# A change to a kernel

A Trainium2 kernel in raw Bass. Each change is traced through the code before it is run; then its result is given, and at the end why.

## The inputs

From the reference program:

~~~python
kernel_name = 'mk_prb_d1_jaxref_r4_610d8c'
~~~

The reference program's inputs, by name, type and shape:

~~~text
L0_attn_x: float32 [1, 2048, 512]
L0_attn_Wq: float32 [512, 512]
L0_attn_Wkv: float32 [512, 256]
L0_attn_Wo: float32 [512, 512]
L0_attn_bo: float32 [512]
L0_ffn_gate_W_packed: int32 [4096, 256]
L0_ffn_gate_scales: float32 [4096, 16]
L0_ffn_up_W_packed: int32 [4096, 256]
L0_ffn_up_scales: float32 [4096, 16]
L0_ffn_down_W_packed: int32 [512, 2048]
L0_ffn_down_scales: float32 [512, 128]
~~~

## The kernel

This version passes the check below. Parts that the changes do not touch are left out, as marked.

~~~python
import math
from contextlib import ExitStack
import numpy as np
import concourse.bass as bass
from concourse import mybir
F32 = mybir.dt.float32
F32R = mybir.dt.float32r
F16 = mybir.dt.float16
BF16 = mybir.dt.bfloat16
I32 = mybir.dt.int32
ALU = mybir.AluOpType
ACT = mybir.ActivationFunctionType
AX = mybir.AxisListType
RMAX = bass.bass_isa.ReduceOp.max
P = 128
T, C = 2048, 512
HEADS, KVH, HD = 16, 4, 32
REP = HEADS // KVH
# ... lines 19 to 21 left out
KT = C // P
CH = 512
NCH = T // CH
TPC = CH // P
NT = T // P
GROUP = 2 * P
NG = MLP // GROUP
WORDS = GROUP * C // 2 // P
SB = WORDS * 2 // BLOCK
assert NG == HEADS
K_FIRST = 3 * 16 * NCH
AUG = 8
NB = 2
XS = 2.0 ** 4
WS = 2.0 ** 8
# ... lines 37 to 42 stand in the diff
GELU_A = 0.044715
SLOTS = 48
PV_LAG = 3
# ... lines 46 to 57 left out
BLOCKS = score_blocks()
# ... lines 59 to 66 left out
assert sum(MAX_PER_SLOT) == NMAX
# ... lines 68 to 70 left out
BLOCKS_BY_TURN = [sum(s <= turn for s in SCORE_SLOTS) for turn in TURN_MAX_AT]
# ... lines 72 to 77 left out
assert max(VALUES_AT) < SLOTS
# ... lines 79 to 82 left out
TURN_W_AT = {31: (0, 0), 32: (0, 1), 36: (1, 0), 37: (1, 1), 41: (2, 0), 42: (2, 1)}
ROW_SUMS_AT = 14
ADD_PARTS_AT, NORMALISE_AT, BIAS_AT = (19, 23), 36, 11
# ... lines 86 to 91 stand in the diff
TURN_FIRST_AT = {(3, 0): 0, (3, 2): 1}
def ffn_pieces():
    out = []
# ... lines 95 to 99 left out
PIECES = ffn_pieces()
assert len(PIECES) == SLOTS
def build(nc, x, Wq, Wkv, Wo, bo, packed, scales, augq, augk, out):
    x_d = x.rearrange("b t c -> (b t) c")
    out_d = out.rearrange("b t c -> (b t) c")
    q_s = nc.dram_tensor("q_parts", [2, HEADS * HD, T], F32, kind="Internal").ap()
    k_s = nc.dram_tensor("k_parts", [2, KVH * HD, T], F32, kind="Internal").ap()
    v_s = nc.dram_tensor("v_parts", [KVH, P, NT, 4 * HD], F16, kind="Internal").ap()
    aug_s = nc.dram_tensor("aug_rows", [HEADS * AUG, T], F32, kind="Internal").ap()
    l_s = nc.dram_tensor("l_parts", [2, LPARTS, T], F32, kind="Internal").ap()
    r_s = nc.dram_tensor("l_recips", [2, T], F32, kind="Internal").ap()
    o_s = nc.dram_tensor("o_heads", [2, HEADS, HD, T], F16, kind="Internal").ap()
    os_s = nc.dram_tensor("column_scales", [2, C], F32, kind="Internal").ap()
    w_s = nc.dram_tensor("wo_tops", [P], F32, kind="Internal").ap()
    with ExitStack() as ctx:
        def sb(name, shape, dt, c=ctx):
            return c.enter_context(nc.sbuf_tensor(name, shape, dt))
        def sem(name):
            return ctx.enter_context(nc.semaphore(name))
        xh = sb("xh", [P, KT, T], F16)
        xl = sb("xl", [P, KT, T], F16)
        acc = sb("acc", [P, NT, C], F32)
        ident = sb("ident", [P, P], F32)
# ... lines 123 to 146 left out
        os_out = sem("os_out")
        with ExitStack() as work:
# ... lines 149 to 153 left out
            wh = [tile(f"wh{b}", [P, 3, 2, C], F16) for b in range(2)]
            wl = [tile(f"wl{b}", [P, 3, 2, C], F16) for b in range(2)]
            cur = [tile(f"cur{b}", [P, 6], F32) for b in range(2)]
            qst = tile("qst", [P, NCH, CH], F32R)
            kst = [tile(f"kst{b}", [P, T], F32R) for b in range(2)]
            vst = tile("vst", [P, NT, 4 * HD], F16)
# ... lines 160 to 163 left out
            p_out = [sem(f"p_out{j}") for j in range(1 + KVH)]
            v_out = sem("v_out")
# ... lines 166 to 175 left out
def output_steps(nc, e, onh, onl, rb):
# ... lines 177 to 196 left out
    def spread_recips(sp, h):
# ... lines 198 to 200 left out
        sp.dma_start(rb[:], r_s[h % 2].rearrange("(c o t) -> c o t", o=1, t=CH).broadcast_to([NCH, HD, CH])
# ... lines 202 to 215 left out
    def output_hi(act, h):
# ... lines 217 to 219 left out
        nc.scalar.activation(onh[:], o3[h % 2][:, 0, :], ACT.Copy).then_inc(ohi_done, 1)
    def output_lo(pool, h):
# ... lines 222 to 224 left out
        nc.gpsimd.tensor_tensor(onl[:], o3[h % 2][:, 0, :], onh[:], ALU.subtract).then_inc(olo_done, 1)
    return load_sums, row_sums, store_recips, spread_recips, add_parts, normalise, output_hi, output_lo
def weight_steps(nc, e, banks):
    packed, ident, sc = e["packed"], e["ident"], e["sc"]
    raw, dec, wf, wh, wl, cur = (e[n] for n in ("raw", "dec", "wf", "wh", "wl", "cur"))
# ... lines 230 to 263 left out
    def turn_weights(pe, m, a, before, maxima):
# ... lines 265 to 269 left out
        for k in range(KT):
            at = a * C + k * P if m < 2 else k * GROUP + a * P
            mm = nc.tensor.transpose(banks[a][:, k * P:(k + 1) * P], wf[:, at:at + P], ident[:])
        mm.then_inc(wturn_done, 1)
    def weights_hi(act, m, a, before, b):
# ... lines 275 to 277 left out
        nc.scalar.activation(wh[b][:, m, a, :], banks[a][:], ACT.Copy,
                             scale=1.0 if m < 2 else cur[b][:, 4 + a:5 + a]).then_inc(wh_done, 1)
    def weights_lo(dve, m, a, before, b):
        dve.wait_ge(wh_done, before * 6 + 2 * m + a + 1)
# ... lines 282 to 287 stand in the diff
    xh, xl, acc, ident, mask_ts, mask_st, sc, tab, oscale, vscale, oback, os_s, os_done, os_out = (
        e[n] for n in ("xh", "xl", "acc", "ident", "mask_ts", "mask_st", "sc", "tab", "oscale", "vscale",
                       "oback", "os_s", "os_done", "os_out"))
    dec, wf, wh, wl, cur, qst, kst, vst, o3 = (
        e[n] for n in ("dec", "wf", "wh", "wl", "cur", "qst", "kst", "vst", "o3"))
    k_in, q_in, p_out, v_out, cur_done = (e[n] for n in ("k_in", "q_in", "p_out", "v_out", "cur_done"))
    with ExitStack() as ctx:
        def sb(name, shape, dt):
            return ctx.enter_context(nc.sbuf_tensor(name, shape, dt))
        def sem(name):
            return ctx.enter_context(nc.semaphore(name))
        xin = [acc[:, i * TPC:(i + 1) * TPC, :] for i in range(2)]
        wqn = acc[:, 2 * TPC:2 * TPC + KT, :]
        sraw = [acc[:, 2 * TPC + KT + m, :] for m in range(3)]
        augs = acc[:, 2 * TPC:2 * TPC + KT, :].rearrange("p k n -> p (k n)")
        augk_in = [t.rearrange("p (c n) -> p c n", n=CH) for t in (dec[:].rearrange("p a w -> p (a w)").bitcast(F32), wf[:])]
        wkv = xl[:, :, (NCH - 1) * CH:].bitcast(F32)
        xt = [[sb(f"xt{part}{i}", [P, KT, CH], F32R) for i in range(2)] for part in range(2)]
        wq = [sb(f"wq{part}", [P, KT, C], F32R) for part in range(2)]
        vst_too = sb("vst_too", [P, NT, 4 * HD], F16)
        wkvs = [t[:].rearrange("p t n -> p (t n)").bitcast(F32R).rearrange("p (k n) -> p k n", k=KT) for t in (vst, vst_too)]
# ... lines 309 to 315 stand in the diff
            at = small[:, used[0]:used[0] + size]
            used[0] += size
            return at.rearrange("p (a b) -> p a b", a=dims[0]) if len(dims) == 2 else at
        stats, mv = table(TPC, 6), table(TPC, 2)
        ve, sd, rs, nt_ = (table(TPC) for _ in range(4))
        big = [table(2 * NG if m < 2 else KT) for m in range(3)]
# ... lines 322 to 336 stand in the diff
        q_lo = sem("q_lo")
        sc_in = sem("sc_in")
# ... lines 339 to 349 left out
        xn_done = sem("xn_done")
        xn_rest = sem("xn_rest")
        turned = sem("turned")
        xthi_done = sem("xthi_done")
        xtlo_done = sem("xtlo_done")
        rs_done = sem("rs_done")
        xh_done = sem("xh_done")
        xl_done = sem("xl_done")
# ... lines 358 to 365 left out
        cleared = sem("cleared")
# ... lines 367 to 373 left out
        os_copied = sem("os_copied")
        NPROJ = 1 + KVH
# ... lines 376 to 378 left out
        load_raw, decode_step, turn_weights, weights_hi, weights_lo = weight_steps(nc, e, w_ps)
        QSCALE = float(np.float32(1 / np.sqrt(np.float32(HD))))
        def as_given(w):
            return w.rearrange("p (r g d) -> p g r d", r=REP, g=KVH)
        def by_heads(w):
            return w.rearrange("p (g r d) -> p g r d", r=REP, g=KVH)
        def wait_stored(eng, n):
            eng.wait_ge(p_out[n % NPROJ], 32 * (n // NPROJ + 1))
        with nc.Block() as block:
            @block.sync
            def _(sp):
                def load_x(c):
                    if c >= 2:
                        sp.wait_ge(turned, KT * (c - 1))
                    sp.dma_start(xin[c % 2], x_d[c * CH:(c + 1) * CH, :].rearrange("(j p) h -> p j h", p=P)
                                 ).then_inc(x_in[c % 2], 16)
                def first_head(c):
                    cols = slice(c * CH, (c + 1) * CH)
                    wait_stored(sp, NPROJ * c)
                    for part, at in ((0, HD), (0, 2 * HD), (1, 3 * HD)):
                        sp.dma_start(kst[0][at:at + HD, cols].bitcast(F32), k_s[part, 0:HD, cols]).then_inc(k_in[0], 16)
                    wait_stored(sp, NPROJ * c + 1)
                    sp.dma_start(qst[0:AUG, c, :].bitcast(F32), aug_s[0:AUG, cols]).then_inc(q_in[c], 16)
                    for part, at in ((0, HD), (1, 2 * HD), (0, 3 * HD)):
                        sp.dma_start(qst[at:at + HD, c, :].bitcast(F32), q_s[part, 0:HD, cols]).then_inc(q_in[c], 16)
                def store_v(c):
# ... lines 405 to 419 stand in the diff
                                 scales[m].rearrange("(t p) b -> p t b", p=P)).then_inc(sc_in, 16)
                sp.dma_start(sraw[2].rearrange("p (k b) -> p k b", k=KT),
# ... lines 422 to 426 left out
                for c in range(NCH):
                    cols = slice(c * CH, (c + 1) * CH)
                    if c + 2 < NCH:
                        load_x(c + 2)
                    for j in range(NPROJ):
                        n = NPROJ * c + j
                        dst = k_s if j == 0 else q_s
                        rows = slice(0, P) if j == 0 else slice((j - 1) * P, j * P)
                        sp.wait_ge(part_lo, n + 1)
                        sp.dma_start(dst[0, rows, cols], ph[n % 2].bitcast(F32)).then_inc(p_out[j], 16)
                        sp.dma_start(dst[1, rows, cols], pl[n % 2].bitcast(F32)).then_inc(p_out[j], 16)
                        if c and j == 1:
                            store_v(c - 1)
# ... lines 440 to 442 left out
                        if (c, j) == (1, 2):
                            sp.wait_ge(aug_out, 16)
                            sp.wait_ge(cleared, CLEARED)
                            first_head(0)
# ... lines 447 to 455 stand in the diff
                    pool.wait_ge(rs_done, c + 1)
                    for j in range(POOL_TILES, TPC):
                        last = nc.gpsimd.tensor_scalar(xin[c % 2][:, j, :], xin[c % 2][:, j, :], mv[:, j, 0:1],
                                                       rs[:, j:j + 1], ALU.subtract, ALU.mult)
                    last.then_inc(xn_rest, 1)
                nc.gpsimd.memset(ident[:], 0.0).then_inc(pool_step, 1)
# ... lines 462 to 464 left out
                nc.gpsimd.affine_select(out=ident[:], in_=ident[:], compare_op=ALU.not_equal, fill=1.0, base=0,
                                        pattern=[[-1, P]], channel_multiplier=1).then_inc(ident_done, 1)
                nc.gpsimd.affine_select(out=mask_ts[:], in_=mask_ts[:], compare_op=ALU.is_ge, fill=-1e30, base=0,
# ... lines 468 to 478 stand in the diff
                    pool.wait_ge(q_hi, k + 1)
                    nc.gpsimd.tensor_tensor(by_heads(wq[1][:, k, :]), as_given(wqn[:, k, :]),
# ... lines 481 to 486 stand in the diff
                    for c in range(NCH):
                        nc.gpsimd.tensor_scalar(kst[b][0:AUG, c * CH:(c + 1) * CH], augk_in[c // 2][0:AUG, c % 2], 1.0,
# ... lines 489 to 498 left out
            @block.tensor
            def _(pe):
# ... lines 501 to 511 stand in the diff
                    mm.then_inc(turned, 1)
                def project(c, j):
                    n = NPROJ * c + j
# ... lines 515 to 520 stand in the diff
                                                  start=(k == 0 and q == 0), stop=(k == KT - 1 and q == 2))
                    mm.then_inc(projected, 1)
                def project_v(c):
                    if c >= 1:
                        pe.wait_ge(v_lo, c)
                    for k in range(KT):
                        for q, (wpart, xpart) in enumerate(TERMS):
                            mm = nc.tensor.matmul(vps[:], wkvs[wpart][:, k, KVH * HD:], xt[xpart][c % 2][:, k, :],
                                                  start=(k == 0 and q == 0), stop=(k == KT - 1 and q == 2))
                    mm.then_inc(v_sum, 1)
                def turn_v(c):
                    pe.wait_ge(vsum_done, c + 1)
                    for j in range(TPC):
# ... lines 534 to 544 stand in the diff
                            pe.wait_ge(q_lo, KT)
# ... lines 546 to 553 stand in the diff
                    project_v(c)
                    if c == NCH - 1:
                        pe.wait_ge(os_done, 1)
                        pe.wait_ge(xl_done, KT * NCH)
                        nc.tensor.transpose(turn[0][0:2 * KT, 0:P], oboth, ident[:]).then_inc(os_turned, 1)
# ... lines 559 to 562 left out
            def _(act):
# ... lines 564 to 566 left out
                def turned_hi(c, k):
                    n = KT * c + k
                    if k == 0 and c >= 2:
                        act.wait_ge(v_sum, c - 1)
                    act.wait_ge(turned, n + 1)
                    nc.scalar.activation(xt[0][c % 2][:, k, :], turn[n % 2][:], ACT.Copy).then_inc(xthi_done, 1)
                    nc.scalar.activation(xh[:, k, c * CH:(c + 1) * CH], turn[n % 2][:], ACT.Copy, scale=XS
                                         ).then_inc(xh_done, 1)
                def values_hi(c):
                    act.wait_ge(v_turned, c + 1)
                    if c == 0:
                        act.wait_ge(vscale_done, 1)
                    if c >= 1:
                        act.wait_ge(v_out, 16 * KVH * c)
# ... lines 581 to 592 stand in the diff
                        n = NPROJ * c + j
                        act.wait_ge(projected, n + 1)
                        if n >= 2:
                            wait_stored(act, n - 2)
                        nc.scalar.activation(ph[n % 2], proj[n % 2][:], ACT.Copy, scale=QSCALE if j else 1.0
# ... lines 598 to 605 stand in the diff
                            for a in range(2):
                                weights_hi(act, TURN_FIRST_AT[c, j], a, 0, 0)
                    act.wait_ge(v_sum, c + 1)
                    if c >= 1:
                        act.wait_ge(v_turned, c)
                    nc.scalar.activation(vsum, vps[:], ACT.Copy).then_inc(vsum_done, 1)
                act.wait_ge(os_turned, 1)
                nc.scalar.activation(orows[0:2 * KT], turn[0][0:2 * KT, 0:P], ACT.Copy).then_inc(os_copied, 1)
# ... lines 614 to 617 left out
            def _(dve):
# ... lines 619 to 622 left out
                    dve.wait_ge(dve_step, steps[0])
                def layer_norm(c):
                    statistics(c)
# ... lines 626 to 637 stand in the diff
                        last = nc.vector.bn_aggr(mv[:, j, :], stats[:, j, :])
                    last.then_inc(stats_done, 1)
                def deviations(c):
                    xc = xin[c % 2]
# ... lines 642 to 650 left out
                    link(nc.vector.tensor_scalar(nt_, nt_, -0.5, 1.5, ALU.mult, ALU.add))
                    nc.vector.tensor_tensor(rs, rs, nt_, ALU.mult).then_inc(rs_done, 1)
                    dve.wait_ge(rs_done, c + 1)
# ... lines 654 to 660 stand in the diff
                    link(nc.vector.scalar_tensor_tensor(dst, idst, -1.0, dst, ALU.mult, ALU.max))
                    link(nc.vector.tensor_scalar(dst, dst, 1 / LIM, LIM, ALU.max, ALU.min))
                    link(nc.vector.tensor_scalar(dst.bitcast(I32), dst.bitcast(I32), 0x7F800000, None, ALU.bitwise_and))
                    link(nc.vector.tensor_scalar(idst.bitcast(I32), dst.bitcast(I32), -1.0, float(254 << 23),
                                                 ALU.mult, ALU.add))
                def row_scales(m):
                    dve.wait_ge(sc_in, 48)
                    if m < 2:
                        src = sraw[m].rearrange("p (t b) -> p t b", b=C // BLOCK)
                        powers(src, big[m], inv[m])
                        link(nc.vector.scalar_tensor_tensor(
                            sc[m][:].rearrange("p g (a b) -> p (g a) b", a=2), src, NIB * WS,
                            inv[m].unsqueeze(2).broadcast_to([P, 2 * NG, C // BLOCK]), ALU.mult, ALU.mult))
# ... lines 674 to 681 left out
                def scale_tables():
                    rows = big[0].rearrange("p (g a) -> p g a", a=2)
                    link(nc.vector.tensor_scalar(tab[:, :, 0:2], rows, float(np.sqrt(GELU_A)) / (XS * WS), None, ALU.mult))
                    link(nc.vector.tensor_scalar(tab[:, :, 2:4], rows, GELU_C / (XS * WS), None, ALU.mult))
# ... lines 686 to 693 left out
                    link(nc.vector.tensor_copy(oboth[:, 0:KT], oscale[:]))
                    nc.vector.tensor_scalar(oboth[:, KT:].bitcast(I32), oscale[:].bitcast(I32), -1.0, float(254 << 23),
                                            ALU.mult, ALU.add).then_inc(os_done, 1)
                    nc.vector.tensor_copy(cur[0][:], tab[:, 0, :]).then_inc(cur_done, 1)
                def turned_lo(c, k):
                    n = KT * c + k
                    dve.wait_ge(xh_done, n + 1)
                    nc.vector.tensor_tensor(xt[1][c % 2][:, k, :], turn[n % 2][:], xt[0][c % 2][:, k, :].bitcast(F32),
                                            ALU.subtract).then_inc(xtlo_done, 1)
                    nc.vector.scalar_tensor_tensor(xl[:, k, c * CH:(c + 1) * CH], turn[n % 2][:], XS,
                                                   xh[:, k, c * CH:(c + 1) * CH], ALU.mult, ALU.subtract
                                                   ).then_inc(xl_done, 1)
                def values_lo(c):
                    dve.wait_ge(v_hi, c + 1)
                    nc.vector.scalar_tensor_tensor(
                        vt[:, :, :, 2, :].rearrange("p j g d -> p (j g) d"), vps[:].rearrange("p (n d) -> p n d", d=HD),
                        vscale[:, 0:1], vt[:, :, :, 0, :].rearrange("p j g d -> p (j g) d"), ALU.mult, ALU.subtract
# ... lines 711 to 717 stand in the diff
                    nc.vector.tensor_reduce(vtop, vmost, AX.X, ALU.max).then_inc(vtop_done, 1)
                def value_scale():
                    dve.wait_ge(vall_done, 1)
                    link(nc.vector.tensor_scalar(vall, vall, 1 / LIM, LIM, ALU.max, ALU.min))
                    link(nc.vector.tensor_scalar(vall.bitcast(I32), vall.bitcast(I32), 0x7F800000, None, ALU.bitwise_and))
                    link(nc.vector.tensor_scalar(vscale[:].bitcast(I32), vall.bitcast(I32), -1.0, float(254 << 23),
                                                 ALU.mult, ALU.add))
                    link(nc.vector.tensor_scalar(vscale[:], vscale[:], VS, None, ALU.mult))
# ... lines 726 to 735 stand in the diff
                        dve.wait_ge(part_hi, n + 1)
                        if n >= 2:
                            wait_stored(dve, n - 2)
                        nc.vector.scalar_tensor_tensor(pl[n % 2], proj[n % 2][:], QSCALE if j else 1.0,
                                                       ph[n % 2].bitcast(F32), ALU.mult, ALU.subtract
# ... lines 741 to 748 stand in the diff
                            deviations(c + 2)
                        if (c, j) in TURN_FIRST_AT:
# ... lines 751 to 764 left out
def main_loop(nc, e):
    q_s, k_s, v_s, aug_s, o_s, l_s, os_s, w_s = (
        e[n] for n in ("q_s", "k_s", "v_s", "aug_s", "o_s", "l_s", "os_s", "w_s"))
    x_d, out_d, bo, raw, dec, wf, sc = (e[n] for n in ("x_d", "out_d", "bo", "raw", "dec", "wf", "sc"))
    xh, xl, acc, ident, mask_ts, mask_st, tab, oback = (
        e[n] for n in ("xh", "xl", "acc", "ident", "mask_ts", "mask_st", "tab", "oback"))
    wh, wl, cur, qst, kst, vst, o3 = (
        e[n] for n in ("wh", "wl", "cur", "qst", "kst", "vst", "o3"))
    Wo, o_out, l_out, on_out, on_done, ohi_done, olo_done, os_out = (
        e[n] for n in ("Wo", "o_out", "l_out", "on_out", "on_done", "ohi_done", "olo_done", "os_out"))
    k_in, v_in, q_in, p_out, v_out, cur_done, wf_done, wturn_done, wl_done = (
        e[n] for n in ("k_in", "v_in", "q_in", "p_out", "v_out", "cur_done", "wf_done", "wturn_done", "wl_done"))
    with ExitStack() as ctx:
# ... lines 778 to 781 left out
        def sem(name):
            return ctx.enter_context(nc.semaphore(name))
# ... lines 784 to 801 left out
        lraw = sb("lraw", [3 * HD, CH], F32)
# ... lines 803 to 809 left out
        wo = [halves[g // 2][:, g % 2, :] for g in range(KVH)]
        woh, wol = (t[0][:, 0:2].rearrange("p m a n -> p (m a) n") for t in (wl, wh))
        freed = [t[:].rearrange("p k t -> p (k t)") for t in (xh, xl)]
        quarters = [freed[0][:, k * T:(k + 1) * T].rearrange("p (g n) -> p g n", g=KVH) for k in range(4)]
        early = [kst[0][:].bitcast(F16)[:, k * T:(k + 1) * T].rearrange("p (g n) -> p g n", g=KVH) for k in range(2)]
        whole = {0: early, 2: quarters[0:2], 3: quarters[2:4]}
        pairs = ([t[0][:, 2] for t in (wh, wl)], [t[:].bitcast(F16).rearrange("p (g n) -> p g n", g=2) for t in raw[0:2]])
# ... lines 817 to 820 left out
        wmost, wleast, wtop, wbest, wscale, yback = (
            sc[0][:, k, 0:width] for k, width in enumerate((KVH, KVH, 1, 1, 1, 1)))
# ... lines 823 to 871 left out
        y_read = sem("y_read")
        out_done = sem("out_done")
# ... lines 874 to 879 stand in the diff
            cols = slice(c * CH, (c + 1) * CH)
            for part in range(2):
# ... lines 882 to 885 left out
        def load_rest(eng, c):
            cols = slice(c * CH, (c + 1) * CH)
            for part in range(2):
                eng.dma_start(out_part(part, c, FULL)[0:(REP - 1) * HD], o_s[part, FULL * REP:LAST, :, cols]
                              .rearrange("r d t -> (r d) t")).then_inc(o_in[c], 16)
        def load_last(eng, part, src):
            for c in range(NCH):
                eng.dma_start(out_part(part, c, KVH - 1)[(REP - 1) * HD:], src[c * HD:(c + 1) * HD, :]
                              ).then_inc(last_in[c], 16)
        def load_x(eng, c):
            tiles = TPC // len(xr[c])
            for k, part in enumerate(xr[c]):
                at = c * CH + k * tiles * P
                eng.dma_start(part, x_d[at:at + tiles * P, :].rearrange("(j p) h -> p j h", p=P)).then_inc(x_back[c], 16)
# ... lines 900 to 910 left out
        with nc.Block() as block:
            @block.sync
            def _(sp):
                def load_k(i, b):
                    for part, at in ((0, HD), (0, 2 * HD), (1, 3 * HD)):
                        sp.dma_start(kst[b][at:at + HD, :].bitcast(F32), k_s[part, bass.ds(i // REP * HD, HD), :]
                                     ).then_inc(k_in[b], 16)
                def load_v(i):
                    sp.dma_start(vst[:], v_s[bass.ds(i // REP, 1)].rearrange("o p t d -> (o p) t d")
                                 ).then_inc(v_in, 16)
                def load_q(i, c):
                    cols = slice(c * CH, (c + 1) * CH)
                    sp.dma_start(qst[0:AUG, c, :].bitcast(F32), aug_s[bass.ds(i * AUG, AUG), cols]).then_inc(q_in[c], 16)
                    for part, at in ((0, HD), (1, 2 * HD), (0, 3 * HD)):
# ... lines 925 to 930 stand in the diff
                for m in range(3):
                    load_raw(sp, m, 1)
                def body(i, par, pair):
# ... lines 934 to 940 left out
                    if i == 0:
                        sp.wait_ge(os_out, 16)
                        for row, src in ((column_inv, os_s[1]), (bias, bo)):
                            sp.dma_start(row, src.rearrange("(o n) -> o n", o=1).broadcast_to([P, C])).then_inc(bias_in, 16)
                    for c in range(NCH):
                        if i == LAST and c == NCH - 2:
                            spread_tops()
                        if i == LAST and c == NCH - 1:
                            sp.wait_ge(wo_lo, KVH)
                            load_x(sp, 0)
# ... lines 951 to 968 left out
                def gather_o(i, c, par):
# ... lines 970 to 973 left out
                    if c == 0 and i == 1:
                        sp.wait_ge(acc_done, after(NT))
                    cols = slice(c * CH, (c + 1) * CH)
                    sp.dma_start(l_s[par, 0:1, cols], oraw[c % 2][VPARTS * HD:VPARTS * HD + 1, :]
                                 ).then_inc(l_out[c % 2], 16)
                    sp.dma_start(l_s[par, 1:LPARTS, cols], lraw[0:(LPARTS - 1) * HD:HD, :]
                                 ).then_inc(l_out[c % 2], 16)
                    for part in range(VPARTS):
                        sp.dma_start(o3[par][c * HD:(c + 1) * HD, part, :],
                                     oraw[c % 2][part * HD:(part + 1) * HD, :]).then_inc(o_out[c % 2], 16)
# ... lines 984 to 987 left out
                def load_early():
                    sp.wait_ge(wf_done, 6 * HEADS)
                    sp.wait_ge(wturn_done, 6 * HEADS)
                    for g in range(KVH):
                        sp.dma_start(wo[g], Wo.rearrange("(r g d) n -> g r d n", r=REP, g=KVH)[g]).then_inc(wo_in, 16)
# ... lines 993 to 996 left out
                    sp.dma_start(column, os_s[0].rearrange("(o n) -> o n", o=1).broadcast_to([P, C])).then_inc(column_in, 16)
# ... lines 998 to 1010 left out
                for n in range(NT):
                    sp.wait_ge(y_read, n + 1)
                    sp.dma_start(out_d[n * P:(n + 1) * P, :], acc[:, n, :]).then_inc(out_done, 16)
                sp.wait_ge(out_done, 16 * NT)
                sp.wait_ge(on_out, 32 * LAST)
            @block.tensor
            def _(pe):
                def down(wave, t, half, dst):
                    g, n = wave // NCH, wave * TPC + t
                    for q in range(3 * half, 3 * half + 3):
# ... lines 1021 to 1028 left out
                        rhs = (wh, wl, wh)[term][g % 2][:, 2, b, :]
                        mm = nc.tensor.matmul(dst[:], lhs, rhs, start=(q == 0), stop=(q == 5))
                    if half:
                        mm.then_inc(down_done, 1)
                def body(i, par, pair):
                    def mlp(s, half):
# ... lines 1035 to 1042 left out
                        for q in range(6 * part + 3 * half, 6 * part + 3 * half + 3):
# ... lines 1044 to 1046 left out
                            lhs = (wh, wl, wh)[term][par][:, m, a, k * P:(k + 1) * P]
                            rhs = (xh, xh, xl)[term][:, k, w * CH:(w + 1) * CH]
                            mm = nc.tensor.matmul(dst[:], lhs, rhs, start=(q == 0), stop=(q == 11))
                        if part and half:
                            mm.then_inc(gate_done if m == 0 else up_done, 1)
                    def maximum(n):
# ... lines 1053 to 1058 left out
                        mm = nc.tensor.matmul(dst[:, 0:cols], qst[:, c, t * P:(t + 1) * P],
                                                 kst[par][:, m * CH:m * CH + cols], start=True, stop=True)
                        mm.then_inc(max_done, 1)
                    def turn_max(c):
# ... lines 1063 to 1066 left out
                        for t in range(TPC):
                            mm = nc.tensor.matmul(score_ps[0:NB, t * P:(t + 1) * P], nmx[:, t, :], identr[:],
                                                  start=True, stop=True)
                        mm.then_inc(maxt_done, 1)
                    def score(n):
                        c, tiles, _ = BLOCKS[n]
# ... lines 1073 to 1075 left out
                        for j, col, tok in tiles:
                            width = CH - tok
                            mm = nc.tensor.matmul(score_ps[:, col:col + width], kst[par][:, j * P:(j + 1) * P],
                                                  qst[:, c, tok:CH], start=True, stop=True,
                                                  skip_group_check=True)
                        mm.then_inc(score_done, 1)
                    def product(bank, g, n, src, of, start):
                        c, tiles, _ = BLOCKS[n]
                        for j, col, tok in tiles:
                            mm = nc.tensor.matmul(
                                bank[g * HD:(g + 1) * HD, tok:CH], vst[:, j, of * HD:(of + 1) * HD],
# ... lines 1087 to 1089 left out
                    def values(batch):
# ... lines 1091 to 1105 left out
                        for k, n in enumerate(blocks):
                            product(o_ps, 0, n, phi, 0, first and k == 0)
                            product(o_ps, 1, n, phi, 2, first and k == 0)
                            mm = product(o_ps, 2, n, plo, 0, first and k == 0)
                            product(o_ps, 3, *ones[k], 1, first and k == 0)
                        if count == 3:
                            mm.then_inc(pv_done, 1)
                        for k in range(count):
                            g = (k + 3) % 4
                            mm = product(o_ps if g == 3 else l_ps, g, *ones[count + k], 1,
                                         first and c > 0 and 0 < k < 4)
                            if k + 4 >= count:
                                mm.then_inc(pv_done, 1)
# ... lines 1119 to 1136 left out
                def project(n, groups):
                    c, t = n // TPC, n % TPC
                    for g in groups:
                        for q, (part, rhs) in enumerate(((0, woh), (0, wol), (1, woh))):
                            mm = nc.tensor.matmul(y_ps[n % len(y_ps)][:], out_part(part, c, g)[:, t * P:(t + 1) * P],
                                                  rhs[:, g, :], start=(g == 0 and q == 0), stop=(g == KVH - 1 and q == 2))
                    if KVH - 1 in groups:
                        mm.then_inc(y_done, 1)
                loop(pe, body)
                first, last = range(KVH - 1), range(KVH - 1, KVH)
                pe.wait_ge(wo_lo, KVH)
# ... lines 1148 to 1172 left out
            def _(act):
                act.wait_ge(pshift_done, 1)
                def body(i, par, pair):
                    def square(n):
# ... lines 1177 to 1179 left out
                        nc.scalar.activation(gl[a][:], gate_ps[:], ACT.Square,
                                             scale=cur[par][:, a:a + 1]).then_inc(square_done, 1)
                    def tanh(n):
                        a = n % 2
                        act.wait_ge(inner_done, i * GU + n + 1)
                        nc.scalar.activation(gl[a][:], gl[a][:], ACT.Tanh,
                                             scale=cur[par][:, 2 + a:3 + a]).then_inc(tanh_done, 1)
# ... lines 1187 to 1195 left out
                    def prob_hi(n):
# ... lines 1197 to 1199 left out
                        nc.scalar.activation(phi[n % PP][:, 0:cols], p32[n % PR][:, 0:cols], ACT.Copy).then_inc(phi_done, 1)
                    def max_rows(c):
                        act.wait_ge(maxt_done, after(i * NCH + c + 1))
                        nc.scalar.activation(qst[0:NB, c, :], score_ps[0:NB, :], ACT.Copy).then_inc(brow_done, 1)
                    def o_copy(c):
# ... lines 1205 to 1209 left out
                        nc.scalar.activation(oraw[c % 2][:], o_ps[:], ACT.Copy).then_inc(oraw_done, 1)
                        if i * NCH + c:
                            act.wait_ge(l_out[(c + 1) % 2], ((i * NCH + c - 1) // 2 + 1) * 16 * L_DMAS)
                        nc.scalar.activation(lraw[:], l_ps[0:3 * HD, :], ACT.Copy).then_inc(oraw_done, 1)
# ... lines 1214 to 1236 left out
                def wo_high(g):
# ... lines 1238 to 1240 left out
                    nc.scalar.activation(woh[:, g, :], wo[g], ACT.Copy, scale=wscale).then_inc(wo_hi, 1)
# ... lines 1242 to 1258 left out
            def _(dve):
                def accumulate(n, bank):
# ... lines 1261 to 1263 left out
                    nc.vector.tensor_tensor(acc[:, n % NT, :], bank[:], before, ALU.add).then_inc(acc_done, 1)
                def body(i, par, pair):
# ... lines 1266 to 1289 left out
                    def causal(n):
                        dve.wait_ge(score_done, i * NBLK + n + 1)
                        for j, col, tok in BLOCKS[n][1]:
                            last = nc.vector.tensor_tensor(score_ps[:, col:col + P], score_ps[:, col:col + P],
                                                           mask_st[:], ALU.add)
                        last.then_inc(masked_done, 1)
# ... lines 1296 to 1321 left out
                    for s in range(SLOTS + 2):
                        if i and s == ROW_SUMS_AT:
                            row_sums(dve, i - 1)
                        last = PIECES[s - 1] if 1 <= s <= SLOTS else ("", 0, 0, 0)
# ... lines 1326 to 1365 left out
                def wo_max(g):
                    dve.wait_ge(wo_in, 16 * KVH)
# ... lines 1368 to 1371 left out
                    if g == KVH - 1:
                        dve.wait_ge(wmax_done, 2 * KVH)
                        nc.vector.scalar_tensor_tensor(wmost, wleast, -1.0, wmost, ALU.mult, ALU.max).then_inc(wmax_done, 1)
                        dve.wait_ge(wmax_done, 2 * KVH + 1)
# ... lines 1376 to 1395 left out
                def scale_sums(c):
                    part = acc[:, c * TPC:(c + 1) * TPC, :]
                    dve.wait_ge(acc_done, after((HEADS - 1) * NT + (c + 1) * TPC))
# ... lines 1399 to 1402 left out
                def add_x(c):
# ... lines 1404 to 1406 left out
                    for k, x in enumerate(xr[c]):
                        part = acc[:, c * TPC + k * tiles:c * TPC + (k + 1) * tiles, :]
                        last = nc.vector.tensor_tensor(part, part, x, ALU.add)
                    last.then_inc(base_done, 1)
# ... lines 1411 to 1413 left out
                nc.vector.tensor_scalar(identr[:], ident[:], 1.0, 1.0, ALU.mult, ALU.mult).then_inc(identr_done, 1)
# ... lines 1415 to 1433 left out
            def _(pool):
                def body(i, par, pair):
                    def prob_lo(n):
# ... lines 1437 to 1439 left out
                        nc.gpsimd.tensor_tensor(plo[n % PP][:, 0:cols], p32[n % PR][:, 0:cols],
                                                phi[n % PP][:, 0:cols], ALU.subtract).then_inc(plo_done, 1)
# ... lines 1442 to 1470 left out
def _alibi_rows():
    start = 2.0 ** (-2.0 ** (-(np.log2(HEADS) - 3.0)))
    pos = np.arange(T, dtype=np.float64)
    rows = np.zeros((HEADS, AUG, T))
# ... lines 1475 to 1480 left out
        rows[i, 2], rows[i, 3] = hi, lo
        rows[i, 4] = _round12(a)
        rows[i, 5] = a - rows[i, 4]
        rows[i, 6] = _round12(c)
        rows[i, 7] = c - rows[i, 6]
# ... lines 1486 to 1507 left out
~~~

## The check

Each version is built for the chip and then run in the instruction-level simulator with its race detector on. The run must end, and the outputs must be finite and agree with the reference within bounds. A version can fail by a data race, a semaphore race, a deadlock, NaN or inf, wrong values, a read of memory that it has not written, or a refusal by the build. The simulator fills memory that was never written with NaN and refuses most reads of bytes that still belong to an earlier tile.

## Change 1, to the kernel above

~~~diff
--- before.py
+++ after.py
@@ -37,6 +37,7 @@
 NIB = 2.0 ** 14
 IS = 2.0 ** -10
 LIM = 2.0 ** 60
+OROWS_AT = C - P
 VS = 2.0 ** 5
 OS = 2.0 ** 8
 GELU_C = 0.7978845608028654
@@ -86,6 +87,7 @@
 OUTPUT_HI_AT, OUTPUT_LO_AT = 38, 39
 WO_MAX_AT, WO_SCALE_AT, WO_HI_AT = (17, 18, 19, 20), 29, (31, 32, 33, 34)
 NORM_STEP = 1
+TURN_X_AT = ({1: (0, 1), 2: (2,), 3: (3,)}, {j: (j,) for j in range(4)})
 SCALES_AT = {(0, 4): 0, (1, 4): 1, (2, 1): 2}
 TABLES_AT = (2, 2)
 DECODE_FIRST_AT = {(2, 4): 0, (3, 0): 1, (3, 2): 2}
@@ -282,6 +284,17 @@
         nc.vector.scalar_tensor_tensor(wl[b][:, m, a, :], banks[a][:], 1.0 if m < 2 else cur[b][:, 4 + a:5 + a],
                                        wh[b][:, m, a, :], ALU.mult, ALU.subtract).then_inc(wl_done, 1)
     return load_raw, decode_step, turn_weights, weights_hi, weights_lo
+def storing_steps(e):
+    v_s, os_s, wh, acc, v_out, os_out = (e[n] for n in ("v_s", "os_s", "wh", "acc", "v_out", "os_out"))
+    vt = wh[1][:, 0:2].rearrange("p m a n -> p (m a n)").rearrange("p (j g a d) -> p j g a d", j=TPC, g=KVH, a=4)
+    orows = acc[:, NT - 1, OROWS_AT:OROWS_AT + P]
+    def store_values(sp, c):
+        for g in range(KVH):
+            sp.dma_start(v_s[g, :, TPC * c:TPC * (c + 1), :],
+                         vt[:, :, g, :, :].rearrange("p j a d -> p j (a d)")).then_inc(v_out, 16)
+    def store_scales(sp):
+        sp.dma_start(os_s.rearrange("r (k p) -> (r k) p", p=P), orows[0:2 * KT]).then_inc(os_out, 16)
+    return vt, orows, store_values, store_scales
 def preamble(nc, e):
     (x_d, Wq, Wkv, scales, augq, augk, q_s, k_s, v_s, aug_s) = (
         e[n] for n in ("x_d", "Wq", "Wkv", "scales", "augq", "augk", "q_s", "k_s", "v_s", "aug_s"))
@@ -309,7 +322,7 @@
         ph = [o3[0][:, i, :].bitcast(F32R) for i in range(2)]
         pl = [o3[0][:, 2, :].bitcast(F32R), wl[1][:, 0].rearrange("p a n -> p (a n)").bitcast(F32R)]
         vsum = wh[1][:, 2].rearrange("p a n -> p (a n)").bitcast(F32)
-        vt = wh[1][:, 0:2].rearrange("p m a n -> p (m a n)").rearrange("p (j g a d) -> p j g a d", j=TPC, g=KVH, a=4)
+        vt, orows, store_values, _ = storing_steps(e)
         small, used = acc[:, NT - 1, :], [0]
         def table(*dims):
             size = int(np.prod(dims))
@@ -322,15 +335,19 @@
         inv = [table(2 * NG if m < 2 else KT) for m in range(3)]
         rr = table(2 * NG)
         rmax, rall, rinv = (table(1) for _ in range(3))
-        oboth, orows = table(2 * KT), table(P)
+        oboth = table(2 * KT)
         vmost, vleast = table(KT), table(KT)
         vtop, vall = table(1), table(1)
+        assert used[0] <= OROWS_AT
         turn = [ctx.enter_context(nc.psum_tensor(f"turn{i}", [P, CH], F32)) for i in range(2)]
         proj = [ctx.enter_context(nc.psum_tensor(f"proj{i}", [P, CH], F32)) for i in range(2)]
         w_ps = [ctx.enter_context(nc.psum_tensor(f"w_ps{i}", [P, CH], F32)) for i in range(2)]
         vps = ctx.enter_context(nc.psum_tensor("vps", [P, CH], F32))
+        first_ps = (*turn, *w_ps)
+        x_half = [sem(f"x_half{i}") for i in range(2)]
         x_in = [sem(f"x_in{i}") for i in range(2)]
-        w_in = sem("w_in")
+        wkv_in = sem("wkv_in")
+        wq_in = sem("wq_in")
         kv_hi = sem("kv_hi")
         kv_lo = sem("kv_lo")
         q_hi = sem("q_hi")
@@ -405,15 +422,16 @@
                     sp.wait_ge(v_lo, c + 1)
                     if c == 0:
                         sp.wait_ge(vt_filled, 2)
-                    for g in range(KVH):
-                        sp.dma_start(v_s[g, :, TPC * c:TPC * (c + 1), :],
-                                     vt[:, :, g, :, :].rearrange("p j a d -> p j (a d)")).then_inc(v_out, 16)
-                load_x(0)
+                    store_values(sp, c)
+                for h in range(2):
+                    rows = slice(h * TPC // 2, (h + 1) * TPC // 2)
+                    sp.dma_start(xin[0][:, rows, :], x_d[h * CH // 2:(h + 1) * CH // 2, :].rearrange("(j p) h -> p j h", p=P)
+                                 ).then_inc(x_half[h], 16)
+                sp.dma_start(wkv, Wkv.rearrange("(k p) n -> p k n", p=P)).then_inc(wkv_in, 16)
                 for h in range(2):
                     sp.dma_start(augk_in[h][0:AUG], augk[:, h * 2 * CH:(h + 1) * 2 * CH].rearrange("p (c n) -> p c n", n=CH)
                                  ).then_inc(augk_loaded, 16)
-                sp.dma_start(wkv, Wkv.rearrange("(k p) n -> p k n", p=P)).then_inc(w_in, 16)
-                sp.dma_start(wqn, Wq.rearrange("(k p) n -> p k n", p=P)).then_inc(w_in, 16)
+                sp.dma_start(wqn, Wq.rearrange("(k p) n -> p k n", p=P)).then_inc(wq_in, 16)
                 load_x(1)
                 for m in range(2):
                     sp.dma_start(sraw[m].rearrange("p (t b) -> p t b", b=C // BLOCK),
@@ -447,9 +465,6 @@
                             first_head(1)
                         if c >= 2 and j == 2:
                             first_head(c)
-                store_v(NCH - 1)
-                sp.wait_ge(os_copied, 1)
-                sp.dma_start(os_s.rearrange("r (k p) -> (r k) p", p=P), orows[0:2 * KT]).then_inc(os_out, 16)
             @block.gpsimd
             def _(pool):
                 def normalise(c):
@@ -468,11 +483,9 @@
                                         pattern=[[-1, P]], channel_multiplier=1).then_inc(pool_step, 1)
                 nc.gpsimd.affine_select(out=mask_st[:], in_=mask_st[:], compare_op=ALU.is_ge, fill=-1e30, base=0,
                                         pattern=[[1, P]], channel_multiplier=-1).then_inc(pool_step, 1)
-                for b in range(2):
-                    nc.gpsimd.memset(kst[b][0:HD, :].bitcast(F32), 0.0).then_inc(cleared, 1)
-                nc.gpsimd.memset(qst[0:HD, :, :].bitcast(F32), 0.0).then_inc(cleared, 1)
                 nc.gpsimd.memset(vt[:, :, :, 1, :], 1.0).then_inc(vt_filled, 1)
                 nc.gpsimd.memset(vt[:, :, :, 3, :], 0.0).then_inc(vt_filled, 1)
+                nc.gpsimd.memset(qst[0:HD, :, :].bitcast(F32), 0.0).then_inc(cleared, 1)
                 pool.wait_ge(kv_hi, 1)
                 nc.gpsimd.tensor_tensor(wkvs[1], wkv, wkvs[0].bitcast(F32), ALU.subtract).then_inc(kv_lo, 1)
                 for k in range(KT):
@@ -481,6 +494,8 @@
                                             by_heads(wq[0][:, k, :]).bitcast(F32), ALU.subtract).then_inc(q_lo, 1)
                 pool.wait_ge(vtop_done, 1)
                 nc.gpsimd.partition_all_reduce(vall, vtop, P, RMAX).then_inc(vall_done, 1)
+                for b in range(2):
+                    nc.gpsimd.memset(kst[b][0:HD, :].bitcast(F32), 0.0).then_inc(cleared, 1)
                 pool.wait_ge(augk_loaded, 32)
                 pool.wait_ge(cleared, CLEARED)
                 for b in range(2):
@@ -501,11 +516,10 @@
                 def turn_x(c, k):
                     n = KT * c + k
                     if k == 0:
-                        pe.wait_ge(xn_done, c + 1)
+                        pe.wait_ge(xn_done, TPC + c)
                         if c >= 2:
                             pe.wait_ge(xn_rest, c - 1)
-                    if n >= 2:
-                        pe.wait_ge(xl_done, n - 1)
+                    pe.wait_ge(xl_done, n - 1 if n >= KT + 2 else k + 1)
                     for j in range(TPC):
                         mm = nc.tensor.transpose(turn[n % 2][:, j * P:(j + 1) * P],
                                                  xin[c % 2][:, j, k * P:(k + 1) * P], ident[:])
@@ -515,6 +529,8 @@
                     if n >= 2:
                         pe.wait_ge(part_lo, n - 1)
                     for k in range(KT):
+                        if n == 0:
+                            pe.wait_ge(xtlo_done, k + 1)
                         for q, (wpart, xpart) in enumerate(TERMS):
                             lhs = wkvs[wpart][:, k, 0:KVH * HD] if j == 0 else wq[wpart][:, k, (j - 1) * P:j * P]
                             mm = nc.tensor.matmul(proj[n % 2][:], lhs, xt[xpart][c % 2][:, k, :],
@@ -534,11 +550,16 @@
                         mm = nc.tensor.transpose(vps[:, j * P:(j + 1) * P], vsum[:, j * P:(j + 1) * P], ident[:])
                     mm.then_inc(v_turned, 1)
                 pe.wait_ge(ident_done, 1)
-                for k in range(KT):
-                    turn_x(0, k)
+                for j in range(TPC):
+                    pe.wait_ge(xn_done, j + 1)
+                    for k in range(KT):
+                        mm = nc.tensor.transpose(first_ps[k][:, j * P:(j + 1) * P], xin[0][:, j, k * P:(k + 1) * P], ident[:])
+                        if j == TPC - 1:
+                            mm.then_inc(turned, 1)
                 for c in range(NCH):
-                    pe.wait_ge(xtlo_done, KT * (c + 1))
-                    if c == 0:
+                    if c:
+                        pe.wait_ge(xtlo_done, KT * (c + 1))
+                    else:
                         pe.wait_ge(kv_lo, 1)
                     for j in range(NPROJ):
                         if c == 0 and j == 1:
@@ -546,8 +567,8 @@
                         project(c, j)
                         if c and j == 0:
                             turn_v(c - 1)
-                        if c + 1 < NCH and j >= 1:
-                            turn_x(c + 1, j - 1)
+                        for k in TURN_X_AT[c > 0].get(j, ()) if c + 1 < NCH else ():
+                            turn_x(c + 1, k)
                         if (c, j) in TURN_FIRST_AT:
                             for a in range(2):
                                 turn_weights(pe, TURN_FIRST_AT[c, j], a, 0, None)
@@ -581,12 +602,17 @@
                     nc.scalar.activation(vt[:, :, :, 0, :], vps[:].rearrange("p (j g d) -> p j g d", j=TPC, g=KVH),
                                          ACT.Copy, scale=vscale[:, 0:1]).then_inc(v_hi, 1)
                 root(0)
-                act.wait_ge(w_in, 32)
+                act.wait_ge(wkv_in, 16)
                 nc.scalar.activation(wkvs[0], wkv, ACT.Copy).then_inc(kv_hi, 1)
                 for k in range(KT):
-                    turned_hi(0, k)
+                    act.wait_ge(turned, k + 1)
+                    nc.scalar.activation(xt[0][0][:, k, :], first_ps[k][:], ACT.Copy).then_inc(xthi_done, 1)
+                act.wait_ge(wq_in, 16)
                 for k in range(KT):
                     nc.scalar.activation(by_heads(wq[0][:, k, :]), as_given(wqn[:, k, :]), ACT.Copy).then_inc(q_hi, 1)
+                for k in range(KT):
+                    act.wait_ge(xtlo_done, k + 1)
+                    nc.scalar.activation(xh[:, k, 0:CH], first_ps[k][:], ACT.Copy, scale=XS).then_inc(xh_done, 1)
                 root(1)
                 for c in range(NCH):
                     for j in range(NPROJ):
@@ -598,8 +624,8 @@
                                              ).then_inc(part_hi, 1)
                         if c and j == 0:
                             values_hi(c - 1)
-                        if c + 1 < NCH and j >= 1:
-                            turned_hi(c + 1, j - 1)
+                        for k in TURN_X_AT[c > 0].get(j, ()) if c + 1 < NCH else ():
+                            turned_hi(c + 1, k)
                         if c + 2 < NCH and j == NORM_STEP + 1:
                             root(c + 2)
                         if (c, j) in TURN_FIRST_AT:
@@ -626,12 +652,15 @@
                     deviations(c)
                 def statistics(c):
                     xc = xin[c % 2]
-                    dve.wait_ge(x_in[c % 2], 16 * (c // 2 + 1))
+                    if c:
+                        dve.wait_ge(x_in[c % 2], 16 * ((c + 1) // 2))
                     for j in range(TPC):
+                        if c == 0 and j % 2 == 0:
+                            dve.wait_ge(x_half[j // 2], 16)
                         last = nc.vector.bn_stats(stats[:, j, :], xc[:, j, :])
                     link(last)
                     if c:
-                        dve.wait_ge(xn_done, c)
+                        dve.wait_ge(xn_done, TPC + c - 1)
                     if c >= 3:
                         dve.wait_ge(xn_rest, c - 2)
                     for j in range(TPC):
@@ -654,7 +683,10 @@
                     for j in range(TPC if c < 2 else POOL_TILES):
                         last = nc.vector.tensor_scalar(xc[:, j, :], xc[:, j, :], mv[:, j, 0:1], rs[:, j:j + 1],
                                                        ALU.subtract, ALU.mult)
-                    last.then_inc(xn_done, 1)
+                        if c == 0:
+                            last.then_inc(xn_done, 1)
+                    if c:
+                        last.then_inc(xn_done, 1)
                 def powers(src, dst, idst):
                     link(nc.vector.tensor_reduce(dst, src, AX.X, ALU.max))
                     link(nc.vector.tensor_reduce(idst, src, AX.X, ALU.min))
@@ -711,7 +743,7 @@
                     ).then_inc(v_lo, 1)
                 def value_bound():
                     wv = wkv[:, :, KVH * HD:]
-                    dve.wait_ge(w_in, 32)
+                    dve.wait_ge(wkv_in, 16)
                     link(nc.vector.tensor_reduce(vmost, wv, AX.X, ALU.max))
                     link(nc.vector.tensor_reduce(vleast, wv, AX.X, ALU.min))
                     link(nc.vector.scalar_tensor_tensor(vmost, vleast, -1.0, vmost, ALU.mult, ALU.max))
@@ -726,10 +758,15 @@
                     nc.vector.tensor_scalar(oback[:], vall, 1 / VS, None, ALU.mult).then_inc(vscale_done, 1)
                 layer_norm(0)
                 for k in range(KT):
-                    turned_lo(0, k)
+                    dve.wait_ge(xthi_done, k + 1)
+                    nc.vector.tensor_tensor(xt[1][0][:, k, :], first_ps[k][:], xt[0][0][:, k, :].bitcast(F32),
+                                            ALU.subtract).then_inc(xtlo_done, 1)
                 value_bound()
                 layer_norm(1)
-                value_scale()
+                for k in range(KT):
+                    dve.wait_ge(xh_done, k + 1)
+                    nc.vector.scalar_tensor_tensor(xl[:, k, 0:CH], first_ps[k][:], XS, xh[:, k, 0:CH],
+                                                   ALU.mult, ALU.subtract).then_inc(xl_done, 1)
                 for c in range(NCH):
                     for j in range(NPROJ):
                         n = NPROJ * c + j
@@ -741,8 +778,10 @@
                                                        ).then_inc(part_lo, 1)
                         if c and j == 0:
                             values_lo(c - 1)
-                        if c + 1 < NCH and j >= 1:
-                            turned_lo(c + 1, j - 1)
+                        for k in TURN_X_AT[c > 0].get(j, ()) if c + 1 < NCH else ():
+                            turned_lo(c + 1, k)
+                        if (c, j) == (0, 3):
+                            value_scale()
                         if c + 2 < NCH and j == NORM_STEP:
                             statistics(c + 2)
                         if c + 2 < NCH and j == NORM_STEP + 1:
@@ -874,6 +913,7 @@
         load_raw, decode_step, turn_weights, weights_hi, weights_lo = weight_steps(nc, e, pair_ps)
         (load_sums, row_sums, store_recips, spread_recips, add_parts, normalise, output_hi, output_lo
          ) = output_steps(nc, e, onh, onl, rb)
+        _, _, store_values, store_scales = storing_steps(e)
         FULL = KVH - 1
         FULL_DMAS = (2, 4, 2, 2)
         def load_full(eng, c):
@@ -925,6 +965,8 @@
                         sp.dma_start(qst[at:at + HD, c, :].bitcast(F32), q_s[part, bass.ds(i * HD, HD), cols]).then_inc(q_in[c], 16)
                 for seeded in SEEDED:
                     sp.sem_inc(seeded, 1)
+                store_values(sp, NCH - 1)
+                store_scales(sp)
                 sp.wait_ge(v_out, 16 * KVH * NCH)
                 for stored in p_out:
                     sp.wait_ge(stored, 32 * NCH)
~~~

### Trace

1. Hunks in order.
- `OROWS_AT` = 384; `TURN_X_AT` schedules the transposes of the next chunk.
- `storing_steps`: names `vt`, `orows` (acc tile 15, columns 384..511), and the stores to `v_s` (`v_out`) and `os_s` (`os_out`).
- Preamble tables: `orows` leaves `table`; new assert; `first_ps` = turn0, turn1, w_ps0, w_ps1; semaphores `x_half`, `wkv_in`, `wq_in` replace `w_in`.
- SP: chunk 0 loads in two halves; loads reordered; the tail `store_v(NCH - 1)`, `wait_ge(os_copied, 1)` and the `os_s` store are removed.
- Pool: memsets of `kst` and `qst` reordered (`cleared`).
- PE: new counts for `xn_done`, `xl_done`; `xtlo_done` wait inside project 0; chunk 0 transposed into `first_ps`.
- ACT and DVE: chunk 0 split into an xt pass and an xh/xl pass; `x_in`, `xn_done` counts; `value_scale` moved to (0, 3).
- `main_loop`: SP issues `store_values(3)` and `store_scales` with no wait in front.

2. Waits removed with the SP tail: `v_lo >= 4` (inside `store_v`) and `os_copied >= 1`. Is the new store in `main_loop` ordered after DVE's `values_lo(3)` and ACT's copy into `orows`? Only the boundary between the two `nc.Block()` scopes can order them. The printed passing code gives evidence for that boundary: `main_loop` allocates new PSUM banks (`score_ps`, `pair_ps`) and SBUF tensors after the preamble's `ExitStack` frees its own, with none of the preamble's local semaphores in reach. The Trainium skill does not say what the end of a Block does; the evidence points to a full barrier, and this is the unproven point.

3. Who overwrites `vt` (wh[1], m = 0, 1) and `orows` in the main loop while the stores read? SP follows the stores with `sp.wait_ge(v_out, 16 * KVH * NCH)` = 256, met by 4 chunks × 4 DMAs × 16, before `load_raw(sp, m, 1)`. `weights_hi` into wh[1] depends on raw load, decode and `turn_weights`, so it lies behind that wait. For `orows`: `sp.wait_ge(os_out, 16)` at i == 0 precedes the loads that increment `bias_in`; the first write of acc tile 15 is `accumulate`, whose waits and operand `before` are in lines left out. The old store was likewise only awaited there, in SP's body. `tab`, `oback` are not in those columns.

4. Table space: stats 24, mv 8, four of 4 = 16, big 32+32+4 = 68, inv 68, rr 32, 3, oboth 8, vmost/vleast 8, 2: total 237 ≤ 384, assert holds. `orows` columns 384..511 of tile 15 overlap nothing; `sraw` uses tiles 12..14, `wqn` 8..11. PSUM count is unchanged at 7 banks in the printed lines.

5. `x_in`/`x_half`. Chunk 0 no longer increments `x_in[0]`. c=1 waits `x_in[1] >= 16`; c=2 waits `x_in[0] >= 16*(3//2)` = 16, its first load; c=3 waits `x_in[1] >= 32`, after loads 1 and 3. `x_half[0]` covers tiles 0, 1 and is awaited at j=0; `x_half[1]` at j=2. `load_x(2)` waits `turned >= 4`: all four increments sit on the j=3 transposes, and the Trainium skill, "TensorE: Matmul & The Clock Gate", states that matmuls start and end in program order, so all 16 reads of `xin[0]` are done. `load_x(3)` waits `turned >= 8` and so follows statistics(1), making the wait for 16 there unambiguous.

6. `xn_done`: chunk 0 gives 1..4, chunk c gives 4+c. PE `turn_x` waits `TPC + c` = 5, 6, 7; DVE statistics waits `TPC + c - 1` = 4, 5, 6, the last normalisation on DVE that reads `mv`. PE's first loop waits j+1 for tile j. Consistent. Lines of `root` are left out; they are not in the diff.

7. Banks of `first_ps`. ACT reads bank k after `turned >= k+1`; later PE transposes go to banks k+1.., other banks. DVE reads bank k after `xthi_done >= k+1` while ACT reads k+1. ACT's second read waits `xtlo_done >= k+1`; DVE's second waits `xh_done >= k+1`. Each bank is read by one engine at a time, which the Trainium skill, "PSUM — Partial Sum Buffer", demands even of two readers.

8. Reuse of those banks. `turn_x` waits `xl_done`: n=4 → 1 (xl from turn0), n=5 → 2 (turn1), n=6 → 5 (`turned_lo` n=4, same bank), n=15 → 14 (n=13). `xl_done` counts 1..4 for chunk 0, n+1 afterwards. `w_ps` is first rewritten at (3, 0), after PE has waited `xl_done >= 10` in `turn_x(2, 3)`. The `oboth` transpose waits 16. All closed.

9. `xt` reads. Project 0 waits `xtlo_done >= k+1` per k, which implies `xthi_done`; later projections of chunk 0 follow in PE order. `kv_lo` covers both `wkvs` parts. `turned_lo` reads `xt[0]` after `xh_done >= n+1`, issued behind the `xthi_done` copy on ACT as before. `turned_hi(2, 0)` waits `v_sum >= 1` before overwriting `xt[.][0]`.

10. `wkv` aliases xl columns 1536..2047, written by `turned_lo(3, k)` at c=2. Its readers: ACT copy, Pool subtract (`kv_lo`, awaited by PE before the `turned` that feeds it), `value_bound` on DVE with links. Ordered. `wqn`: ACT waits `wq_in`; Pool reads after `q_hi`. The reuse of those bytes as `augs` is in lines left out.

11. Deadlock? ACT order: root(0), kv_hi, xthi×4, q_hi×4, xh×4, root(1). DVE: layer_norm(0), xtlo×4, value_bound, layer_norm(1) (needs root(1), which needs only `var_done` and earlier ACT work depending on xtlo), xl×4, loop. PE: project(0,0), `q_lo >= 4` from Pool, project(0,1), turn_x(1,0), (1,1) needing `xn_done >= 5`, `xl_done >= 1, 2`: available. Project(0,2) waits `part_lo >= 1`; turn_x(1,2) waits `xl_done >= 5` from DVE at j=1, after `xh_done >= 5` from ACT at j=1. For c ≥ 1, j=0: project, turn_v(c-1), turn_x(c+1, 0); ACT: ph, values_hi(c-1), turned_hi. `turned_hi(2,0)` needs `v_sum >= 1`, already given. `values_hi(1)` needs `v_out >= 64` from `store_v(0)` at (1,1) on SP. `value_scale` at (0,3) waits `vall_done`, which Pool gives after `vtop_done`; ACT needs `vscale_done` only at (1,0); `scale_tables` comes at (2,2). No cycle appears.

12. Pool memsets. `cleared` still gets three printed increments, and both waits use the full `CLEARED`. The `kst` memsets precede `pool.wait_ge(cleared, CLEARED)`, and SP's `first_head(0)` waits the same count; rows 0..31 against DMA rows 32..127. `vt_filled` is unchanged. `augk_loaded` is still 32.

13. Every count in the reworked preamble closes on a printed line, and no new operand is illegal. The riskiest accesses are the two unguarded stores at the head of `main_loop`, reading `vt` and `orows`; they rest on the Block boundary of step 2, and their later overwrite is held by `sp.wait_ge(v_out, 16 * KVH * NCH)` and the `os_out` wait. If the boundary did not order them, a data race or a read of memory not yet written would come first. The forecast is a pass.

Verdict before the run: it passes the check (chance of passing: 80 in 100).

### Result

The version passed the check. It also gave the right result on a Trainium2 chip.

## Why change 1 passed

A near version failed with a data race:

~~~text
PsumBankConflict: PSUM bank conflict (core 0): Activation READ(turn0) and the earlier DVE READ(turn0) both use PSUM bank 0, partitions 0-31, and nothing orders them: the earlier instruction is DVE instruction #20 and engine Activation is only synchronized with DVE instructions through #19.
Prior Instruction I-902 : DVE TensorTensor wait:S[xthi_done]>=1 out=[dt.float32r@xt10_set:[[2048, 128], [1, 512]]] in=[dt.float32@turn0_set:[[512, 128], [1, 512]], dt.float32@xt00_set:[[2048, 128], [1, 512]]] op=AluOpType.subtract  update:S[xtlo_done]++1
[cut]
~~~

From that version to this one:

~~~diff
--- before.py
+++ after.py
@@ -612,4 +612,5 @@
                     nc.scalar.activation(by_heads(wq[0][:, k, :]), as_given(wqn[:, k, :]), ACT.Copy).then_inc(q_hi, 1)
                 for k in range(KT):
+                    act.wait_ge(xtlo_done, k + 1)
                     nc.scalar.activation(xh[:, k, 0:CH], first_ps[k][:], ACT.Copy, scale=XS).then_inc(xh_done, 1)
                 root(1)
~~~

The change splits chunk 0 into two passes over the four banks of `first_ps`, so each bank is read four times, by ScalarE, VectorE, ScalarE, VectorE. The deciding rule is in the Trainium skill, "PSUM — Partial Sum Buffer": two engines on one bank and quadrant at once collide, reads against reads included. The message agrees with it.

The weak link is ScalarE's second read, the copy into `xh[:, k, 0:CH]`. In `turned_hi` and `turned_lo` both ScalarE reads come first and VectorE waits `xh_done`; the new order puts VectorE's subtract between them. `act.wait_ge(xtlo_done, k + 1)` holds the copy until that subtract has finished with bank k.

The near version lacks this line. Its message names I-902, the subtract that waits `xthi_done>=1`, reads `turn0` and increments `xtlo_done`: k = 0, as `first_ps[0]` is `turn0`. The later Activation read is cut from the message; the printed lines leave only the `xh` copy for k = 0, the instruction that the added wait precedes, since every later ScalarE read of `turn0` follows a PE write that waits `xl_done`. The waits ahead of it (among them `turned` and `wq_in`) do not reach I-902: the message has Activation synchronized only through DVE instruction #19, and the subtract is #20. On a chip the overlap could raise the collision error and return wrong data (not run).

The two unguarded stores in `main_loop` raised no race in the run.

The trace in hindsight. Step 7 decided it: it followed the four reads of each `first_ps` bank and named the `xtlo_done >= k+1` wait. The table total recounts to 237, and the `x_in`, `xn_done` and `xl_done` counts hold. Step 13 ranked the `main_loop` stores as riskiest; the near version broke at step 7's line instead. Step 2 inferred a barrier at the Block boundary; the clean race run settles that the detector saw those stores ordered, without showing by what. Steps 3, 6 and 10 left points on omitted lines (`accumulate`, `root`, `augs`), and step 11 assumed the waits of `root(1)`; the run shows no race or deadlock there.

To carry over. When a change reorders or splits the ScalarE and VectorE reads of one PSUM bank and quadrant, list the reads in order and find a semaphore wait or a barrier between each consecutive pair on different engines. Two reads need it as much as a write and a read.
